# A change to a kernel

A Trainium2 kernel in raw Bass. Each change is traced through the code before it is run; then its result is given, and at the end why.

## The inputs

From the reference program:

~~~python
kernel_name = 'mk_xattn_ffn_d1_seqx_r4_6b7252'
~~~

The reference program's inputs, by name, type and shape:

~~~text
x: float32 [2, 512, 1024]
ctx_4096: float32 [2, 1024, 1024]
L0_xattn_x1_scale: float32 [1]
L0_xattn_x1_zp: float32 [1]
L0_xattn_x2_scale: float32 [1]
L0_xattn_x2_zp: float32 [1]
L0_ffn_gate_w: float32 [8, 1024]
L0_ffn_base_w: float32 [1024, 1024]
L0_ffn_base_b: float32 [1024]
L0_ffn_lora_A: float32 [8, 16, 1024]
L0_ffn_lora_B: float32 [8, 1024, 16]
~~~

## The kernel

This version passes the check below. Parts that the changes do not touch are left out, as marked.

~~~python
from contextlib import ExitStack
import concourse.bass as bass
# ... lines 3 to 9 stand in the diff
P = 128
HALF = 512
QMAX = 255.0
CENTRE = 128.0
ROUND = 1.5 * 2.0 ** 23
EPS = 1e-5
SCALING = 2.0
RING = 5
def xattn_ffn(nc, x, ctx, scales, w_t, ag_t, b_t, base_b, out):
    NB, S, D = x.shape
    S2 = ctx.shape[1]
    TILES = NB * S // P
    TPB = S // P
    KT = D // P
    CT = S2 // P
    AG = ag_t.shape[1] // KT
    ER = b_t.shape[0]
    E = AG - ER
    R = ER // E
    assert ER == P and D == 2 * HALF and CT == KT
    x_d = x.rearrange("b (t p) d -> (b t) p d", p=P)
    out_d = out.rearrange("b (t p) d -> (b t) p d", p=P)
    ctx_d = ctx.rearrange("b (k p) d -> (b k) p d", p=P)
    w_d = w_t.rearrange("(k p) o -> k p o", p=P)
    with ExitStack() as stack:
        def sb(name, shape, dt):
            return stack.enter_context(nc.sbuf_tensor(name, shape, dt))
        def psum(name, shape, dt=F32):
            return stack.enter_context(nc.psum_tensor(name, shape, dt))
        def sem(name):
# ... lines 40 to 46 stand in the diff
        ag_lo = sb("ag_lo", [P, KT, AG], F32R)
        b_hi = sb("b_hi", [P, D], F32R)
        b_lo = sb("b_lo", [P, D], F32R)
        y = sb("y", [P, D], F32)
# ... lines 51 to 65 stand in the diff
        lt_lo = sb("lt_lo", [P, P], F32R)
        q_in = sb("q_in", [P, 4], F32)
        q_rec = sb("q_rec", [P, 4], F32)
        q_d = sb("q_d", [P, 4], F32)
        q_ss = sb("q_ss", [P, 4], F32)
        stats = sb("stats", [P, 2, 6], F32)
        mv = sb("mv", [P, 2, TILES, 2], F32)
        ve = sb("ve", [P, 2, TILES], F32)
        ln_v = sb("ln_v", [P, 2, TILES], F32)
        r0 = sb("r0", [P, 2, TILES], F32)
        r_n = sb("r_n", [P, 2, TILES], F32)
        r_h = sb("r_h", [P, 2, TILES], F32)
        rstd = sb("rstd", [P, 2, TILES], F32)
        rowsum = sb("rowsum", [P, TILES], F32)
        rowfix = sb("rowfix", [P, TILES], F32)
        lg = sb("lg", [P, E], F32)
        top = sb("top", [P, 8], F32)
        top_i = sb("top_i", [P, 8], U32)
        top_f = sb("top_f", [P, 2], F32)
        ex = sb("ex", [P, 1], F32)
        den = sb("den", [P, 1], F32)
        wts = sb("wts", [P, 2], F32)
        hot = sb("hot", [P, 3, E], F32)
        ps_even = [psum(f"ps_even{h}", [P, HALF]) for h in range(2)]
        ps_odd = [psum(f"ps_odd{h}", [P, HALF]) for h in range(2)]
        ps_att = [psum(f"ps_att{h}", [P, HALF]) for h in range(2)]
        ps_t = psum("ps_t", [P, HALF])
        ps_g = psum("ps_g", [P, HALF])
# ... lines 94 to 103 stand in the diff
        consts = sem("consts")
        q_ready = sem("q_ready")
        dve_step = sem("dve_step")
        pool_step = sem("pool_step")
        var_ready = [sem(f"var_ready{i}") for i in range(2)]
        logv_ready = [sem(f"logv_ready{i}") for i in range(2)]
        r0_ready = [sem(f"r0_ready{i}") for i in range(2)]
        xn_ready = sem("xn_ready")
        xrelu_ready = sem("xrelu_ready")
        xround_ready = sem("xround_ready")
        c1_ready = sem("c1_ready")
        c1t_psum = sem("c1t_psum")
        c1t_ready = sem("c1t_ready")
        crelu_ready = sem("crelu_ready")
        cround_ready = sem("cround_ready")
        c2_ready = sem("c2_ready")
        csum_ready = sem("csum_ready")
        colsum_psum = sem("colsum_psum")
        zfix_ready = sem("zfix_ready")
        att_done = sem("att_done")
        att_taken = sem("att_taken")
        x1_ready = sem("x1_ready")
        y_ready = sem("y_ready")
        xb_ready = sem("xb_ready")
        yt_psum = sem("yt_psum")
        yhi_ready = sem("yhi_ready")
        ylo_ready = sem("ylo_ready")
        ag_hi_ready = sem("ag_hi_ready")
        ag_ready = sem("ag_ready")
        whi_ready = sem("whi_ready")
        wlo_ready = sem("wlo_ready")
        bhi_ready = sem("bhi_ready")
        blo_ready = sem("blo_ready")
        ag_done = sem("ag_done")
        top_ready = sem("top_ready")
        ex_ready = sem("ex_ready")
        loww_ready = sem("loww_ready")
        lowt_psum = sem("lowt_psum")
        lthi_ready = sem("lthi_ready")
        ltlo_ready = sem("ltlo_ready")
# ... lines 144 to 163 stand in the diff
                if i >= RING:
                    kind, k = loads[i - RING]
                    if kind == "c":
                        sp.wait_ge(c2_ready, k + 1)
                    elif kind == "w":
                        sp.wait_ge(wlo_ready, k + 1)
                    elif kind == "a":
                        sp.wait_ge(ag_ready, 1)
                    else:
                        sp.wait_ge(blo_ready, 1)
                kind, k = key
# ... lines 175 to 196 stand in the diff
                    sp.wait_ge(out_ready, 2 * t + h + 1)
                    sp.dma_start(out_d[t][:, cols], x_sb[:, t, cols]).then_inc(stored, 16)
            sp.wait_ge(stored, 32 * TILES)
        @block.gpsimd
        def _(pool):
            steps = [0]
            def chain(ins):
                steps[0] += 1
                ins.then_inc(pool_step, 1)
                pool.wait_ge(pool_step, steps[0])
            chain(pool.memset(ident_f[:, :], 0.0))
# ... lines 208 to 216 stand in the diff
                pool.wait_ge(cround_ready, k + 1)
                if k >= CT:
# ... lines 219 to 232 stand in the diff
                pool.tensor_tensor(x_sb[:, t, :], x_sb[:, t, :], zfix[:, :], ALU.add).then_inc(x1_ready, 1)
            def add_bias(t):
                if t == 0:
                    pool.wait_ge(bias_in, 16)
                pool.wait_ge(y_ready, t + 1)
# ... lines 238 to 252 stand in the diff
        @block.scalar
        def _(act):
            def first_guess(ln, t):
                act.wait_ge(var_ready[ln], t + 1)
                act.activation(ln_v[:, ln, t:t + 1], ve[:, ln, t:t + 1], ACT.Ln).then_inc(logv_ready[ln], 1)
                act.wait_ge(logv_ready[ln], t + 1)
                act.activation(r0[:, ln, t:t + 1], ln_v[:, ln, t:t + 1], ACT.Exp,
                               scale=-0.5).then_inc(r0_ready[ln], 1)
            def relu_x(t):
                act.wait_ge(q_ready, 1)
                act.wait_ge(xn_ready, t + 1)
                act.activation(xq[:, t % 2, :], xq[:, t % 2, :], ACT.Relu, bias=q_in[:, 1:2],
                               scale=q_rec[:, 0:1]).then_inc(xrelu_ready, 1)
            def integers_x(t):
                act.wait_ge(xround_ready, t + 1)
                if t >= 2:
# ... lines 269 to 281 stand in the diff
                act.activation(slot(("c", k)), slot(("c", k)), ACT.Relu, bias=q_in[:, 3:4],
                               scale=q_rec[:, 2:3]).then_inc(crelu_ready, 1)
            def zero_point_columns(b):
                act.wait_ge(colsum_psum, b + 1)
                if b == 1:
# ... lines 287 to 292 stand in the diff
                arrived(act, ("w", k))
                act.activation(w_hi[:, k, :], slot(("w", k)), ACT.Copy).then_inc(whi_ready, 1)
            def split_b_hi():
                arrived(act, ("b", 0))
                act.activation(b_hi[:, :], slot(("b", 0)), ACT.Copy).then_inc(bhi_ready, 1)
            def split_ag_hi():
                arrived(act, ("a", 0))
                act.activation(ag_hi[:, :, :].rearrange("p k n -> p (k n)"), slot(("a", 0)), ACT.Copy).then_inc(ag_hi_ready, 1)
            def split_y_hi(t, g):
# ... lines 302 to 308 stand in the diff
                act.activation(ex[:, :], top[:, 0:1], ACT.Exp, bias=top[:, 1:2], scale=-1.0).then_inc(ex_ready, 1)
            def split_low_hi(t):
                act.wait_ge(lowt_psum, t + 1)
                if t >= 1:
                    act.wait_ge(ffn_done, t)
                act.activation(lt_hi[:, :], low_t, ACT.Copy).then_inc(lthi_ready, 1)
# ... lines 315 to 328 stand in the diff
            relu_context(6)
            integers_x(2)
            relu_context(7)
            first_guess(0, 3)
# ... lines 333 to 340 stand in the diff
            split_w_hi(1)
            split_y_hi(0, 0)
# ... lines 343 to 379 stand in the diff
            def chain(ins):
                steps[0] += 1
                ins.then_inc(dve_step, 1)
                dve.wait_ge(dve_step, steps[0])
            def quant_constants():
                dve.wait_ge(q_loaded, 64)
                dve.reciprocal(q_rec[:, :], q_in[:, :]).then_inc(q_ready, 1)
                chain(dve.tensor_scalar(q_d[:, :], q_in[:, :], -1.0, CENTRE, ALU.mult, ALU.add))
                chain(dve.tensor_tensor(ss, q_in[:, 0:1], q_in[:, 2:3], ALU.mult))
                chain(dve.tensor_tensor(ssd1, ss, q_d[:, 1:2], ALU.mult))
                chain(dve.tensor_tensor(ssd2, ss, q_d[:, 3:4], ALU.mult))
                dve.tensor_scalar(ssdd, ssd1, q_d[:, 3:4], float(S2), ALU.mult, ALU.mult).then_inc(q_ready, 1)
            def variance(ln, t):
                if ln == 0:
                    dve.wait_ge(x_in[t], 16)
                else:
                    dve.wait_ge(x1_ready, t + 1)
                for h in range(2):
                    ins = dve.bn_stats(stats[:, h, :], x_sb[:, t, h * HALF:(h + 1) * HALF])
                    chain(ins)
                chain(dve.bn_aggr(mv[:, ln, t, :], stats[:, :, :].rearrange("p a b -> p (a b)")))
                dve.tensor_scalar(ve[:, ln, t:t + 1], mv[:, ln, t, 1:2], EPS, None, ALU.add).then_inc(var_ready[ln], 1)
            def sharpen(ln, t):
                v, r = ve[:, ln, t:t + 1], r0[:, ln, t:t + 1]
                dve.wait_ge(r0_ready[ln], t + 1)
                chain(dve.scalar_tensor_tensor(out=r_n[:, ln, t:t + 1], in0=r, scalar=r, in1=v,
                                               op0=ALU.mult, op1=ALU.mult))
                chain(dve.tensor_scalar(r_h[:, ln, t:t + 1], r_n[:, ln, t:t + 1], -0.5, 1.5, ALU.mult, ALU.add))
                chain(dve.tensor_tensor(rstd[:, ln, t:t + 1], r_h[:, ln, t:t + 1], r, ALU.mult))
            def normalise_x(t):
                sharpen(0, t)
                if t >= 2:
                    dve.wait_ge(c1_ready, t - 1)
                dve.tensor_scalar(xq[:, t % 2, :], x_sb[:, t, :], mv[:, 0, t, 0:1], rstd[:, 0, t:t + 1],
                                  ALU.subtract, ALU.mult).then_inc(xn_ready, 1)
            def round_x(t):
                dve.wait_ge(xrelu_ready, t + 1)
                dve.tensor_scalar(xq[:, t % 2, :], xq[:, t % 2, :], QMAX, ROUND, ALU.min,
                                  ALU.add).then_inc(xround_ready, 1)
            def round_context(k):
                dve.wait_ge(crelu_ready, k + 1)
                dve.tensor_scalar(slot(("c", k)), slot(("c", k)), QMAX, ROUND, ALU.min,
                                  ALU.add).then_inc(cround_ready, 1)
            def add_attention(t):
                dve.wait_ge(att_done, t + 1)
                if t == 0:
                    dve.wait_ge(q_ready, 2)
                for h in range(2):
                    cols = slice(h * HALF, (h + 1) * HALF)
# ... lines 429 to 434 stand in the diff
                    dve.wait_ge(yt_psum, 2 * t)
                dve.tensor_scalar(y[:, :], x_sb[:, t, :], mv[:, 1, t, 0:1], rstd[:, 1, t:t + 1],
                                  ALU.subtract, ALU.mult).then_inc(y_ready, 1)
# ... lines 438 to 444 stand in the diff
                dve.wait_ge(whi_ready, k + 1)
                dve.tensor_tensor(w_lo[:, k, :], slot(("w", k)), w_hi[:, k, :].bitcast(F32),
                                  ALU.subtract).then_inc(wlo_ready, 1)
            def split_ag_lo():
                dve.wait_ge(ag_hi_ready, 1)
                dve.tensor_tensor(ag_lo[:, :, :].rearrange("p k n -> p (k n)"), slot(("a", 0)),
                                  ag_hi[:, :, :].rearrange("p k n -> p (k n)").bitcast(F32),
                                  ALU.subtract).then_inc(ag_ready, 1)
            def split_b_lo():
                dve.wait_ge(bhi_ready, 1)
                dve.tensor_tensor(b_lo[:, :], slot(("b", 0)), b_hi[:, :].bitcast(F32),
                                  ALU.subtract).then_inc(blo_ready, 1)
            def top_logits(t):
                dve.wait_ge(ag_done, t + 1)
                chain(dve.tensor_copy(lg[:, :], ps_g[:, ER:AG]))
                dve.max(top[:, :], lg[:, :]).then_inc(top_ready, 1)
                dve.wait_ge(top_ready, t + 1)
                chain(dve.max_index(top_i[:, :], top[:, :], lg[:, :]))
                chain(dve.tensor_copy(top_f[:, :], top_i[:, 0:2]))
            def weigh_low(t):
                dve.wait_ge(ex_ready, t + 1)
                chain(dve.tensor_scalar(den[:, :], ex[:, :], 1.0, 1.0 / SCALING, ALU.add, ALU.mult))
                chain(dve.reciprocal(wts[:, 0:1], den[:, :]))
                chain(dve.tensor_tensor(wts[:, 1:2], wts[:, 0:1], ex[:, :], ALU.mult))
                for i in range(2):
                    chain(dve.tensor_scalar(hot[:, i, :], iota[:, :], top_f[:, i:i + 1], wts[:, i:i + 1],
                                            ALU.is_equal, ALU.mult))
                chain(dve.tensor_tensor(hot[:, 2, :], hot[:, 0, :], hot[:, 1, :], ALU.add))
                if t >= 1:
                    dve.wait_ge(lowt_psum, t)
                dve.tensor_tensor(low_w[:, :].rearrange("p (e r) -> p e r", e=E),
                                  ps_g[:, 0:ER].rearrange("p (e r) -> p e r", e=E),
                                  hot[:, 2, :].unsqueeze(2).broadcast_to([P, E, R]), ALU.mult).then_inc(loww_ready, 1)
            def split_low_lo(t):
                dve.wait_ge(lthi_ready, t + 1)
                dve.tensor_tensor(lt_lo[:, :], low_t, lt_hi[:, :].bitcast(F32), ALU.subtract).then_inc(ltlo_ready, 1)
            def finish_tile(t):
                dve.wait_ge(ffn_done, t + 1)
                dve.wait_ge(xb_ready, t + 1)
                dve.wait_ge(rowfix_ready, t + 1)
                for h in range(2):
                    cols = slice(h * HALF, (h + 1) * HALF)
# ... lines 487 to 566 stand in the diff
            def wait_t_bank():
                if t_bank_free[0] is not None:
                    pe.wait_ge(*t_bank_free[0])
            def transpose_c1(t):
# ... lines 571 to 595 stand in the diff
                                    start=(k == 0), stop=(k == CT - 1))
                if k == CT - 1:
                    ins.then_inc(att_done, 1)
# ... lines 599 to 612 stand in the diff
            def low_and_gate(t):
                pe.wait_ge(ylo_ready, 2 * t + 2)
                if t == 0:
                    pe.wait_ge(ag_ready, 1)
                else:
                    pe.wait_ge(ltlo_ready, t)
                for k in range(KT):
                    h, l = yt_hi[:, t % 2, k, :], yt_lo[:, t % 2, k, :]
                    pe.matmul(ps_g[:, 0:AG], h, ag_hi[:, k, :], start=(k == 0), stop=False)
                    pe.matmul(ps_g[:, 0:AG], h, ag_lo[:, k, :], start=False, stop=False)
                    ins = pe.matmul(ps_g[:, 0:AG], l, ag_hi[:, k, :], start=False, stop=(k == KT - 1))
                ins.then_inc(ag_done, 1)
            def base(t, k):
                if t == 0:
                    pe.wait_ge(wlo_ready, k + 1)
                if k == 0:
                    if t == 0:
                        pe.wait_ge(zfix_ready, 2)
                    elif t == 1:
                        pe.wait_ge(att_taken, 2 * TPB)
                    else:
                        pe.wait_ge(out_ready, 2 * (t - 1))
                for a, b in ((yt_hi, w_hi), (yt_hi, w_lo), (yt_lo, w_hi)):
                    for h in range(2):
                        pe.matmul(ffn_bank[t % 2][h][:, :], a[:, t % 2, k, :], b[:, k, h * HALF:(h + 1) * HALF],
                                  start=(k == 0 and a is yt_hi and b is w_hi), stop=False)
            def transpose_low(t):
                pe.wait_ge(loww_ready, t + 1)
                pe.transpose(low_t, low_w[:, :], ident_f[:, :]).then_inc(lowt_psum, 1)
            def lora(t):
                pe.wait_ge(ltlo_ready, t + 1)
                if t == 0:
                    pe.wait_ge(blo_ready, 1)
                for h in range(2):
                    cols = slice(h * HALF, (h + 1) * HALF)
                    bank = ffn_bank[t % 2][h][:, :]
                    pe.matmul(bank, lt_hi[:, :], b_hi[:, cols], start=False, stop=False)
# ... lines 650 to 656 stand in the diff
                attention(0, k)
                attention(1, k)
                column_sums_of(k)
            transpose_c1(2)
            transpose_c1(3)
            for k in range(CT):
                attention(2, k)
            for k in range(CT):
                attention(3, k)
            transpose_y(0, 0)
            transpose_y(0, 1)
            for t in range(TILES):
# ... lines 669 to 683 stand in the diff
                    for k in range(CT):
                        attention(t + TPB - 1, k)
_SCALES = ("L0_xattn_x1_scale", "L0_xattn_x1_zp", "L0_xattn_x2_scale", "L0_xattn_x2_zp")
def kernel(**inputs):
    import numpy as _np
    import concourse.bacc as _bacc
    from concourse import mybir as _mybir
    from concourse.bass_utils import run_bass_kernel_spmd as _run
    x = _np.ascontiguousarray(inputs["x"])
    d = x.shape[-1]
    gate_w = _np.asarray(inputs["L0_ffn_gate_w"])
    lora_a = _np.asarray(inputs["L0_ffn_lora_A"]).reshape(-1, d)
    lora_b = _np.asarray(inputs["L0_ffn_lora_B"])
    ag = _np.concatenate([lora_a, gate_w]).T.reshape(d // P, P, -1).transpose(1, 0, 2).reshape(P, -1)
    laid = {"in_x": x, "in_ctx": inputs["ctx_4096"]}
    for name in _SCALES:
        laid["in_" + name] = inputs[name]
    laid["in_w_t"] = _np.asarray(inputs["L0_ffn_base_w"]).T
    laid["in_ag_t"] = ag
    laid["in_b_t"] = lora_b.transpose(0, 2, 1).reshape(-1, lora_b.shape[1])
    laid["in_base_b"] = inputs["L0_ffn_base_b"]
    laid = {name: _np.ascontiguousarray(a) for name, a in laid.items()}
    nc = _bacc.Bacc("TRN2", target_bir_lowering=False, num_devices=1)
    aps = {name: nc.dram_tensor(name, a.shape, _mybir.dt.from_np(a.dtype), kind="ExternalInput").ap()
           for name, a in laid.items()}
    out = nc.dram_tensor("out_x", x.shape, _mybir.dt.float32, kind="ExternalOutput").ap()
    xattn_ffn(nc, aps["in_x"], aps["in_ctx"], [aps["in_" + n] for n in _SCALES], aps["in_w_t"], aps["in_ag_t"],
# ... lines 711 to 713 left out
~~~

## The check

Each version is built for the chip and then run in the instruction-level simulator with its race detector on. The run must end, and the outputs must be finite and agree with the reference within bounds. A version can fail by a data race, a semaphore race, a deadlock, NaN or inf, wrong values, a read of memory that it has not written, or a refusal by the build. The simulator fills memory that was never written with NaN and refuses most reads of bytes that still belong to an earlier tile.

## Change 1, to the kernel above

~~~diff
--- before.py
+++ after.py
@@ -3,7 +3,7 @@
 from concourse import mybir
 F32 = mybir.dt.float32
 F32R = mybir.dt.float32r
-BF16 = mybir.dt.bfloat16
+F16 = mybir.dt.float16
 U32 = mybir.dt.uint32
 ALU = mybir.AluOpType
 ACT = mybir.ActivationFunctionType
@@ -40,7 +40,7 @@
             return stack.enter_context(nc.semaphore(name))
         x_sb = sb("x_sb", [P, TILES, D], F32)
         ring = sb("ring", [P, RING, KT * AG], F32)
-        c2 = sb("c2", [P, CT, D], BF16)
+        c2 = sb("c2", [P, CT, D], F16)
         w_hi = sb("w_hi", [P, KT, D], F32R)
         w_lo = sb("w_lo", [P, KT, D], F32R)
         ag_hi = sb("ag_hi", [P, KT, AG], F32R)
@@ -51,15 +51,14 @@
         yt_hi = sb("yt_hi", [P, 2, KT, P], F32R)
         yt_lo = sb("yt_lo", [P, 2, KT, P], F32R)
         xq = sb("xq", [P, 2, D], F32)
-        c1 = sb("c1", [P, 2, D], BF16)
-        c1t = sb("c1t", [P, 4, KT, P], BF16)
+        c1 = sb("c1", [P, 2, D], F16)
+        c1t = sb("c1t", [P, 4, KT, P], F16)
         zfix = sb("zfix", [P, D], F32)
         bias = sb("bias", [P, D], F32)
-        csum = sb("csum", [P, D], F32R)
+        csum = sb("csum", [P, D], F16)
         ident_f = sb("ident_f", [P, P], F32)
-        ident_b = sb("ident_b", [P, P], BF16)
-        ones_b = sb("ones_b", [P, P], BF16)
-        ones_r = sb("ones_r", [P, P], F32R)
+        ident_h = sb("ident_h", [P, P], F16)
+        ones = sb("ones", [P, P], F16)
         iota = sb("iota", [P, E], F32)
         low_w = sb("low_w", [P, ER], F32)
         lt_hi = sb("lt_hi", [P, P], F32R)
@@ -94,10 +93,13 @@
         ffn_bank = [ps_even, ps_odd]
         def att_bank(t):
             return ps_odd if t < TPB and t % 2 else ps_att
-        ps_tb = ps_t[:, :].bitcast(BF16)
+        def y_bank(t, g):
+            return ps_g if (t, g) == (0, 1) else ps_t
+        ps_th = ps_t[:, :].bitcast(F16)
         low_t = ps_g[:, 256:256 + P]
         x_in = [sem(f"x_in{t}") for t in range(TILES)]
         ring_in = [sem(f"ring_in{r}") for r in range(RING)]
+        spare_in = [sem(f"spare_in{k}") for k in range(TILES - TPB)]
         q_loaded = sem("q_loaded")
         bias_in = sem("bias_in")
         stored = sem("stored")
@@ -144,20 +146,26 @@
         ffn_done = sem("ffn_done")
         rowfix_ready = sem("rowfix_ready")
         out_ready = sem("out_ready")
+        SPARE = TILES - TPB
         ss, ssd1, ssd2, ssdd = (q_ss[:, i:i + 1] for i in range(4))
-        loads = [("c", k) for k in range(CT)] + [("a", 0)] + [("w", k) for k in range(KT)] + [("b", 0)] \
+        loads = [("c", k) for k in range(SPARE, CT)] + [("a", 0)] + [("w", k) for k in range(KT)] + [("b", 0)] \
             + [("c", CT + k) for k in range(CT)]
         at = {key: i for i, key in enumerate(loads)}
         def slot(key):
+            if key not in at:
+                return x_sb[:, TPB + key[1], :]
             return ring[:, at[key] % RING, 0:(KT * AG if key[0] == "a" else D)]
         def arrived(eng, key):
+            if key not in at:
+                eng.wait_ge(spare_in[key[1]], 16)
+                return
             eng.wait_ge(ring_in[at[key] % RING], 16 * (at[key] // RING + 1))
         block = stack.enter_context(nc.Block())
         @block.sync
         def _(sp):
-            for i, s in enumerate(scales):
-                sp.dma_start(q_in[:, i:i + 1], s.rearrange("(a b) -> a b", a=1).broadcast_to([P, 1])).then_inc(q_loaded, 16)
             def load_x(t):
+                if t >= TPB:
+                    sp.wait_ge(c2_ready, t - TPB + 1)
                 sp.dma_start(x_sb[:, t, :], x_d[t]).then_inc(x_in[t], 16)
             def load_ring(key):
                 i = at[key]
@@ -175,22 +183,30 @@
                 src = ctx_d[k] if kind == "c" else w_d[k] if kind == "w" else ag_t if kind == "a" else b_t
                 sp.dma_start(slot(key), src).then_inc(ring_in[i % RING], 16)
             load_x(0)
+            for i, s in enumerate(scales):
+                sp.dma_start(q_in[:, i:i + 1],
+                             s.rearrange("(a b) -> a b", a=1).broadcast_to([P, 1])).then_inc(q_loaded, 16)
             load_x(1)
             for k in range(CT):
-                load_ring(("c", k))
+                if k < SPARE:
+                    sp.dma_start(slot(("c", k)), ctx_d[k]).then_inc(spare_in[k], 16)
+                else:
+                    load_ring(("c", k))
                 if k == 3:
                     load_x(2)
-                if k == 5:
+                if k == 6:
                     load_x(3)
             load_ring(("a", 0))
             for k in range(KT):
                 load_ring(("w", k))
             load_ring(("b", 0))
             sp.dma_start(bias[:, :], base_b.rearrange("(a d) -> a d", a=1).broadcast_to([P, D])).then_inc(bias_in, 16)
-            for t in range(TPB, TILES):
-                load_x(t)
+            load_x(4)
+            load_x(5)
             for k in range(CT):
                 load_ring(("c", CT + k))
+            load_x(6)
+            load_x(7)
             for t in range(TILES):
                 for h in range(2):
                     cols = slice(h * HALF, (h + 1) * HALF)
@@ -208,9 +224,8 @@
             pool.affine_select(out=ident_f[:, :], in_=ident_f[:, :], compare_op=ALU.not_equal, fill=1.0, base=0,
                                pattern=[[-1, P]], channel_multiplier=1).then_inc(consts, 1)
             pool.wait_ge(consts, 1)
-            pool.tensor_copy(ident_b[:, :], ident_f[:, :]).then_inc(consts, 1)
-            pool.memset(ones_b[:, :], 1.0).then_inc(consts, 1)
-            pool.memset(ones_r[:, :].bitcast(F32), 1.0).then_inc(consts, 1)
+            pool.tensor_copy(ident_h[:, :], ident_f[:, :]).then_inc(consts, 1)
+            pool.memset(ones[:, :], 1.0).then_inc(consts, 1)
             for e in range(E):
                 pool.memset(iota[:, e:e + 1], float(e)).then_inc(consts, 1)
             def finish_context(k):
@@ -219,14 +234,6 @@
                     pool.wait_ge(att_done, TPB)
                 pool.tensor_scalar(c2[:, k % CT, :], slot(("c", k)), -(ROUND + CENTRE), 1.0,
                                    ALU.add, ALU.mult).then_inc(c2_ready, 1)
-            def sum_context():
-                pool.wait_ge(c2_ready, 2 * CT)
-                for k in range(1, CT):
-                    a = c2[:, 0, :] if k == 1 else csum[:, :].bitcast(F32)
-                    ins = pool.tensor_tensor(csum[:, :], a, c2[:, k, :], ALU.add)
-                    if k < CT - 1:
-                        chain(ins)
-                ins.then_inc(csum_ready, 1)
             def add_zfix(t):
                 pool.wait_ge(att_taken, 2 * t + 2)
                 pool.wait_ge(zfix_ready, 2 * (t // TPB) + 2)
@@ -238,15 +245,13 @@
                 pool.tensor_tensor(x_sb[:, t, :], x_sb[:, t, :], bias[:, :], ALU.add).then_inc(xb_ready, 1)
             for k in range(CT):
                 finish_context(k)
-            for t in range(TPB):
+            for t in range(1, TPB):
                 add_zfix(t)
             add_bias(0)
-            add_bias(1)
             for k in range(CT):
                 finish_context(CT + k)
-            sum_context()
-            add_bias(2)
-            add_bias(3)
+                if k in (2, 4, 6):
+                    add_bias(k // 2)
             for t in range(TPB, TILES):
                 add_zfix(t)
                 add_bias(t)
@@ -269,13 +274,14 @@
                     act.wait_ge(c1t_psum, t - 1)
                 act.activation(c1[:, t % 2, :], xq[:, t % 2, :], ACT.Copy, bias=-(ROUND + CENTRE),
                                accum_out=rowsum[:, t:t + 1]).then_inc(c1_ready, 1)
+            def zero_point_row(t):
                 act.wait_ge(c1_ready, t + 1)
                 act.mul(rowfix[:, t:t + 1], rowsum[:, t:t + 1], ssd2).then_inc(rowfix_ready, 1)
             def take_c1t(t):
                 act.wait_ge(c1t_psum, t + 1)
                 if t >= 4:
                     act.wait_ge(att_done, t - 3)
-                act.activation(c1t[:, t % 4].rearrange("p k m -> p (k m)"), ps_tb, ACT.Copy).then_inc(c1t_ready, 1)
+                act.activation(c1t[:, t % 4].rearrange("p k m -> p (k m)"), ps_th, ACT.Copy).then_inc(c1t_ready, 1)
             def relu_context(k):
                 act.wait_ge(q_ready, 1)
                 arrived(act, ("c", k))
@@ -287,6 +293,8 @@
                     act.wait_ge(x1_ready, TPB)
                 for h in range(2):
                     bank = ps_even[h] if b == 0 else ps_att[h]
+                    if b == 0 and h == 0:
+                        act.wait_ge(q_ready, 2)
                     act.activation(zfix[:, h * HALF:(h + 1) * HALF], bank[:, :], ACT.Identity, bias=ssdd,
                                    scale=ssd1).then_inc(zfix_ready, 1)
             def split_w_hi(k):
@@ -302,7 +310,7 @@
                 act.wait_ge(yt_psum, 2 * t + g + 1)
                 if t >= 2:
                     act.wait_ge(ffn_done, t - 1)
-                act.activation(yt_hi[:, t % 2, 4 * g:4 * g + 4, :].rearrange("p k m -> p (k m)"), ps_t[:, :],
+                act.activation(yt_hi[:, t % 2, 4 * g:4 * g + 4, :].rearrange("p k m -> p (k m)"), y_bank(t, g)[:, :],
                                ACT.Copy).then_inc(yhi_ready, 1)
             def exp_gate(t):
                 act.wait_ge(top_ready, t + 1)
@@ -315,14 +323,14 @@
             act.preload_act_table_set("natural_log_exp_and_others")
             first_guess(0, 0)
             relu_x(0)
+            relu_context(0)
             first_guess(0, 1)
+            integers_x(0)
             relu_x(1)
-            integers_x(0)
-            take_c1t(0)
-            relu_context(0)
+            relu_context(1)
+            relu_context(2)
             integers_x(1)
-            take_c1t(1)
-            for k in range(1, 6):
+            for k in range(3, 6):
                 relu_context(k)
             first_guess(0, 2)
             relu_x(2)
@@ -333,8 +341,8 @@
             relu_x(3)
             take_c1t(2)
             integers_x(3)
+            zero_point_columns(0)
             take_c1t(3)
-            zero_point_columns(0)
             split_ag_hi()
             split_w_hi(0)
             first_guess(1, 0)
@@ -343,37 +351,33 @@
             split_y_hi(0, 1)
             for k in range(2, KT):
                 split_w_hi(k)
+                if k == 4:
+                    first_guess(1, 1)
             split_b_hi()
-            exp_gate(0)
-            first_guess(1, 1)
-            split_y_hi(1, 0)
-            split_low_hi(0)
-            split_y_hi(1, 1)
-            for k in range(CT):
-                relu_context(CT + k)
-            exp_gate(1)
-            first_guess(1, 2)
-            split_y_hi(2, 0)
-            split_low_hi(1)
-            split_y_hi(2, 1)
-            first_guess(0, 4)
-            relu_x(4)
-            integers_x(4)
-            take_c1t(4)
-            zero_point_columns(1)
-            for t in range(2, TILES):
+            for t in range(TPB):
+                zero_point_row(t)
+            for t in range(TILES):
                 exp_gate(t)
                 if t + 1 < TILES:
-                    first_guess(1, t + 1)
                     split_y_hi(t + 1, 0)
                 split_low_hi(t)
                 if t + 1 < TILES:
                     split_y_hi(t + 1, 1)
-                if t + 3 < TILES:
-                    first_guess(0, t + 3)
-                    relu_x(t + 3)
-                    integers_x(t + 3)
-                    take_c1t(t + 3)
+                if 1 <= t <= TPB:
+                    take_c1t(t + TPB - 1)
+                if t + 2 < TILES and t + 2 != TPB:
+                    first_guess(1, t + 2)
+                if t < 2:
+                    for k in range(CT // 2):
+                        relu_context(CT + t * CT // 2 + k)
+                if t == 2:
+                    zero_point_columns(1)
+                    first_guess(1, t + 2)
+                if t < TPB:
+                    first_guess(0, t + TPB)
+                    relu_x(t + TPB)
+                    integers_x(t + TPB)
+                    zero_point_row(t + TPB)
         @block.vector
         def _(dve):
             steps = [0]
@@ -429,6 +433,21 @@
                     ins = dve.scalar_tensor_tensor(out=x_sb[:, t, cols], in0=att_bank(t)[h][:, :], scalar=ss,
                                                    in1=x_sb[:, t, cols], op0=ALU.mult, op1=ALU.add)
                     ins.then_inc(att_taken, 1)
+            def add_zfix(t):
+                dve.wait_ge(zfix_ready, 2)
+                dve.wait_ge(att_taken, 2 * t + 2)
+                dve.tensor_tensor(x_sb[:, t, :], x_sb[:, t, :], zfix[:, :], ALU.add).then_inc(x1_ready, 1)
+            def take_c1t(t):
+                dve.wait_ge(c1t_psum, t + 1)
+                dve.tensor_copy(c1t[:, t % 4].rearrange("p k m -> p (k m)"), ps_th).then_inc(c1t_ready, 1)
+            def sum_context():
+                for k in range(1, CT):
+                    dve.wait_ge(c2_ready, CT + k + 1)
+                    a = c2[:, 0, :] if k == 1 else csum[:, :]
+                    ins = dve.tensor_tensor(csum[:, :], a, c2[:, k, :], ALU.add)
+                    if k < CT - 1:
+                        chain(ins)
+                ins.then_inc(csum_ready, 1)
             def normalise_x1(t):
                 sharpen(1, t)
                 if t >= 1:
@@ -438,7 +457,7 @@
             def split_y_lo(t, g):
                 dve.wait_ge(yhi_ready, 2 * t + g + 1)
                 ks = slice(4 * g, 4 * g + 4)
-                dve.tensor_tensor(yt_lo[:, t % 2, ks, :].rearrange("p k m -> p (k m)"), ps_t[:, :],
+                dve.tensor_tensor(yt_lo[:, t % 2, ks, :].rearrange("p k m -> p (k m)"), y_bank(t, g)[:, :],
                                   yt_hi[:, t % 2, ks, :].rearrange("p k m -> p (k m)").bitcast(F32),
                                   ALU.subtract).then_inc(ylo_ready, 1)
             def split_w_lo(k):
@@ -487,80 +506,77 @@
                     dve.scalar_tensor_tensor(out=x_sb[:, t, cols], in0=ffn_bank[t % 2][h][:, :],
                                              scalar=rowfix[:, t:t + 1], in1=x_sb[:, t, cols],
                                              op0=ALU.add, op1=ALU.add).then_inc(out_ready, 1)
+            variance(0, 0)
             quant_constants()
-            variance(0, 0)
             normalise_x(0)
             variance(0, 1)
             round_x(0)
+            round_context(0)
             normalise_x(1)
+            round_context(1)
             round_x(1)
-            for k in range(4):
-                round_context(k)
+            take_c1t(0)
+            round_context(2)
+            take_c1t(1)
+            round_context(3)
             variance(0, 2)
             round_context(4)
             round_context(5)
             normalise_x(2)
-            variance(0, 3)
             round_x(2)
             round_context(6)
+            variance(0, 3)
+            round_context(7)
             normalise_x(3)
-            round_context(7)
             round_x(3)
             add_attention(0)
-            add_attention(1)
+            add_zfix(0)
             split_ag_lo()
             variance(1, 0)
+            add_attention(1)
             split_w_lo(0)
             normalise_x1(0)
-            add_attention(2)
             split_w_lo(1)
             split_y_lo(0, 0)
             split_y_lo(0, 1)
+            add_attention(2)
             split_w_lo(2)
+            split_w_lo(3)
+            variance(1, 1)
             add_attention(3)
-            for k in range(3, KT):
+            split_w_lo(4)
+            normalise_x1(1)
+            for k in range(5, KT):
                 split_w_lo(k)
             split_b_lo()
-            top_logits(0)
-            variance(1, 1)
-            weigh_low(0)
-            normalise_x1(1)
-            split_y_lo(1, 0)
-            split_low_lo(0)
-            split_y_lo(1, 1)
-            finish_tile(0)
-            for k in range(CT):
-                round_context(CT + k)
-            top_logits(1)
-            variance(1, 2)
-            weigh_low(1)
-            normalise_x1(2)
-            split_y_lo(2, 0)
-            split_low_lo(1)
-            split_y_lo(2, 1)
-            variance(0, 4)
-            normalise_x(4)
-            round_x(4)
-            finish_tile(1)
-            for t in range(2, TILES):
-                if t + 2 < TILES:
+            for t in range(TILES):
+                if 1 < t and t + 2 < TILES:
                     add_attention(t + 2)
-                if t + 1 < TILES:
-                    variance(1, t + 1)
                 top_logits(t)
-                if t + 3 < TILES:
-                    variance(0, t + 3)
                 weigh_low(t)
                 if t + 1 < TILES:
-                    normalise_x1(t + 1)
                     split_y_lo(t + 1, 0)
                 split_low_lo(t)
                 if t + 1 < TILES:
                     split_y_lo(t + 1, 1)
-                if t + 3 < TILES:
-                    normalise_x(t + 3)
-                    round_x(t + 3)
-                finish_tile(t)
+                if t >= 1:
+                    finish_tile(t - 1)
+                if t + 2 < TILES and t + 2 != TPB:
+                    variance(1, t + 2)
+                    normalise_x1(t + 2)
+                if t < 2:
+                    for k in range(CT // 2):
+                        round_context(CT + t * CT // 2 + k)
+                if t == 1:
+                    sum_context()
+                if t == 2:
+                    variance(1, t + 2)
+                    normalise_x1(t + 2)
+                if t < TPB:
+                    variance(0, t + TPB)
+                    normalise_x(t + TPB)
+                    round_x(t + TPB)
+            finish_tile(TILES - 1)
         @block.tensor
         def _(pe):
             t_bank_free = [None]
@@ -571,25 +587,27 @@
                 wait_t_bank()
                 pe.wait_ge(c1_ready, t + 1)
                 for k in range(KT):
-                    ins = pe.transpose(ps_tb[:, k * P:(k + 1) * P], c1[:, t % 2, k * P:(k + 1) * P], ident_b[:, :])
+                    ins = pe.transpose(ps_th[:, k * P:(k + 1) * P], c1[:, t % 2, k * P:(k + 1) * P], ident_h[:, :])
                 ins.then_inc(c1t_psum, 1)
                 t_bank_free[0] = (c1t_ready, t + 1)
             def transpose_y(t, g):
-                wait_t_bank()
+                if y_bank(t, g) is ps_t:
+                    wait_t_bank()
                 pe.wait_ge(y_ready, t + 1)
                 for k in range(4 * g, 4 * g + 4):
-                    ins = pe.transpose(ps_t[:, (k % 4) * P:(k % 4 + 1) * P], y[:, k * P:(k + 1) * P], ident_f[:, :])
+                    ins = pe.transpose(y_bank(t, g)[:, (k % 4) * P:(k % 4 + 1) * P], y[:, k * P:(k + 1) * P], ident_f[:, :])
                 ins.then_inc(yt_psum, 1)
-                t_bank_free[0] = (ylo_ready, 2 * t + g + 1)
+                if y_bank(t, g) is ps_t:
+                    t_bank_free[0] = (ylo_ready, 2 * t + g + 1)
             def attention(t, k):
                 pe.wait_ge(c2_ready, CT * (t // TPB) + k + 1)
                 if k == 0:
                     pe.wait_ge(c1t_ready, t + 1)
                     if 2 <= t < TPB:
                         pe.wait_ge(att_taken, 2 * t - 2)
-                    if t == TPB:
+                    if t == TPB + 1:
                         pe.wait_ge(zfix_ready, 4)
-                    if t > TPB:
+                    elif t >= TPB:
                         pe.wait_ge(att_taken, 2 * t)
                 for h in range(2):
                     ins = pe.matmul(att_bank(t)[h][:, :], c1t[:, t % 4, k, :], c2[:, k, h * HALF:(h + 1) * HALF],
@@ -599,14 +617,14 @@
             def column_sums(b):
                 if b == 1:
                     pe.wait_ge(csum_ready, 1)
-                    pe.wait_ge(att_taken, 2 * TPB)
+                    pe.wait_ge(att_taken, 2 * TPB + 2)
                     for h in range(2):
-                        ins = pe.matmul(ps_att[h][:, :], ones_r[:, :], csum[:, h * HALF:(h + 1) * HALF],
+                        ins = pe.matmul(ps_att[h][:, :], ones[:, :], csum[:, h * HALF:(h + 1) * HALF],
                                         start=True, stop=True)
                     ins.then_inc(colsum_psum, 1)
             def column_sums_of(k):
                 for h in range(2):
-                    ins = pe.matmul(ps_even[h][:, :], ones_b[:, :], c2[:, k, h * HALF:(h + 1) * HALF],
+                    ins = pe.matmul(ps_even[h][:, :], ones[:, :], c2[:, k, h * HALF:(h + 1) * HALF],
                                     start=(k == 0), stop=(k == CT - 1))
                 if k == CT - 1:
                     ins.then_inc(colsum_psum, 1)
@@ -650,7 +668,7 @@
                     pe.matmul(bank, lt_hi[:, :], b_lo[:, cols], start=False, stop=False)
                     ins = pe.matmul(bank, lt_lo[:, :], b_hi[:, cols], start=False, stop=True)
                 ins.then_inc(ffn_done, 1)
-            pe.wait_ge(consts, 4)
+            pe.wait_ge(consts, 3)
             transpose_c1(0)
             transpose_c1(1)
             for k in range(CT):
@@ -669,15 +687,15 @@
                 low_and_gate(t)
                 for k in range(KT):
                     base(t, k)
-                    if t + 1 < TILES and k == 3:
+                    if t + 1 < TILES and k == 1:
                         transpose_y(t + 1, 0)
-                    if t + 1 < TILES and k == 5:
+                    if k == 3:
+                        transpose_low(t)
+                    if t + 1 < TILES and k == 4:
                         transpose_y(t + 1, 1)
-                    if k == 4:
-                        transpose_low(t)
                     if k == 6 and 1 <= t <= TPB:
                         transpose_c1(t + TPB - 1)
-                    if k == 6 and t == 1:
+                    if k == 3 and t == 2:
                         column_sums(1)
                 lora(t)
                 if 1 <= t <= TPB:
~~~

### Trace

1. Hunks in order.
- `BF16` becomes `F16`: `c2`, `c1`, `c1t`, `ident_h`, `ones`, `ps_th`. `csum` goes from F32R to F16; `ones_r` is removed.
- `y_bank(0, 1)` is `ps_g`. New `spare_in`, `SPARE`; context tiles 0..3 land in `x_sb[:, 4..7]`; `loads` is shortened.
- SP: load order changed; `load_x(t)` for t ≥ 4 waits on `c2_ready`.
- Pool: one `consts` increment fewer; `sum_context` and `add_zfix(0)` leave; `add_bias` is interleaved.
- ACT: `zero_point_row` split off, `q_ready` wait added, `take_c1t(0)` and `take_c1t(1)` leave, new loop.
- DVE: new `add_zfix`, `take_c1t`, `sum_context`; new loop.
- PE: `consts` 4→3, changed `attention` and `column_sums` waits, transposes moved.

2. Sizes. `load_x(4)`..`load_x(7)` and `attention(0..3)` give TILES = 8, TPB = 4, CT = KT = 8, SPARE = 4.

3. Ring. `loads` indices: c4..c7 = 0..3, a = 4, w0..w7 = 5..12, b = 13, c8..c15 = 14..21. Slot reuse follows `loads[i - RING]`: w0 waits `c2_ready` ≥ 5, w4 waits `ag_ready`, c8 waits `wlo_ready` ≥ 5, c12 waits `blo_ready`, c13 waits `c2_ready` ≥ 9. `load_x(4)` overwrites c0's slot after `c2_ready` ≥ 1, Pool's last read; `load_x(7)` needs ≥ 4. Closed by `sp.wait_ge(c2_ready, t - TPB + 1)`.

4. `consts`. Increments: `affine_select`, `ident_h` copy, `ones` memset, then the iota memsets. The threshold 3 covers the first three, as 4 covered four.

5. fp16 `csum`. `round_context` clamps to 0..255 and `finish_context` subtracts 128, so `c2` holds integers in −128..127. Eight terms stay within ±1024, exact in fp16 (integers to 2048). The matmul `ones` × `csum` accumulates fp32 in PSUM. Values are unchanged. Is a 16-bit running sum refused? Each step is a plain `tensor_tensor` add with no accumulator output; the Trainium skill does not say that such an output is barred.

6. New engine operands. DVE `tensor_copy` reads `ps_th` from PSUM; the Trainium skill (PSUM — Partial Sum Buffer) allows VectorE reads of any dtype at element alignment, and a 2-byte transpose writes its input dtype. `ps_g` is [128, 512] fp32, matching four 128-column transposes. Legal.

7. Semaphores with two producers. `c1t_ready`: DVE gives 1 and 2, ACT gives 3 onward. `transpose_c1(2)` waits `c1t_ready` ≥ 2 through `wait_t_bank`, and ACT's `take_c1t(2)` waits `c1t_psum` ≥ 3, so the increments are ordered. `x1_ready`: DVE `add_zfix(0)` gives 1; Pool `add_zfix(1)` waits `att_taken` ≥ 4, incremented by `add_attention(1)`. Before that DVE runs `variance(1, 0)`, which waits `x1_ready` ≥ 1. No Pool increment can exist then, so the value 1 is DVE's.

8. `q_ready`. ACT `zero_point_columns(0)` now waits ≥ 2 for `ssdd` and `ssd1`. `zero_point_row` reads `ssd2` after that wait; `ssd2` was chained before the second increment. `rowsum[t]` is covered by `c1_ready` ≥ t+1.

9. `ps_g` as y bank. `transpose_y(0, 1)` is its first write. `low_and_gate(0)` waits `ylo_ready` ≥ 2, after DVE's read, which itself followed `yhi_ready` ≥ 2. `transpose_y(1, 0)` waits (`ylo_ready`, 1) for `ps_t`. ACT may read `ps_g` while DVE reads `ps_t`: different banks.

10. Early `normalise_x1`. `normalise_x1(t)` waits `yt_psum` ≥ 2t. `normalise_x1(1)` needs both tile-0 transposes, issued before the PE loop. In DVE trip t, `normalise_x1(t + 2)` needs 2t+4, given by `transpose_y(t + 1, 1)` at PE trip t, k = 4, already implied by `split_y_lo(t + 1, 1)`. `add_bias(t)` writes `x_sb` only after `y_ready` ≥ t+1.

11. Trip 0, deadlock question. PE k=1 `transpose_y(1, 0)` needs `y_ready` 2; k=3 `transpose_low(0)` needs `weigh_low(0)`, which comes after `split_b_lo` on DVE; that needs only ACT's `split_b_hi` and the b load (`wlo_ready` ≥ 4). PE's `base(0, k)` waits do not block DVE. `variance(1, 2)` needs Pool `add_zfix(2)`, after `add_attention(2)`. `round_context(8..11)`: loads need `wlo_ready` ≤ 8. `variance(0, 4)`: `load_x(4)` is issued before the c8 load. Pool `finish_context(8)` needs `att_done` ≥ 4. No cycle.

12. Trip 1. Pool order: fc8, fc9, fc10, `add_bias(1)`, fc11, fc12, `add_bias(2)`, fc13, fc14, `add_bias(3)`, fc15. `add_bias(2)` needs `y_ready` 3 (DVE trip 0). `add_bias(3)` needs `y_ready` 4 from `normalise_x1(3)`, placed before `sum_context` in trip 1. The c13..c15 loads need `c2_ready` 9..11, met from fc8..fc10. `finish_tile(0)` needs `lora(0)`, `xb_ready` 1, `rowfix_ready` 1. ACT `take_c1t(4)` needs PE k=6 of trip 1, which needs `c1_ready` 5 (trip 0) and `ylo_ready` 6 from `split_y_lo(2, 1)`. `sum_context` at k=1 waits `c2_ready` ≥ 10, covering `c2[:, 0]` and `c2[:, 1]`; the last waits 16. `load_x(6)` follows the c15 load and is needed only in trip 2.

13. Trip 2. `attention(4)` ends PE trip 1, waiting `att_taken` ≥ 8. DVE `add_attention(4)` opens trip 2 and gives 10. `column_sums(1)` at k=3 waits `csum_ready` and `att_taken` ≥ 10, so `ps_att` is free. PE needs `weigh_low(2)` there, which follows. ACT `zero_point_columns(1)` waits `colsum_psum` 2 and `x1_ready` ≥ 4 before overwriting `zfix`. It comes after `take_c1t(5)` (PE k=6, `c1_ready` 6, `ylo_ready` 8), none needing `zfix`. Pool `add_zfix(4)` (`att_taken` 10, `zfix_ready` 4) gives `x1_ready` 5; DVE `variance(1, 4)`, ACT `first_guess(1, 4)`, `normalise_x1(4)` follow. For `ps_att`, `attention(5)` waits only `zfix_ready` ≥ 4, which implies `att_taken` ≥ 10.

14. FFN banks and last trips. `base(t, 0)` waits `out_ready` ≥ 2(t−1), that is `finish_tile(t - 2)`, run in DVE trip t−1 after `ffn_done` t−1. `add_attention(5..7)` open trips 3..5, after `attention` at the end of PE trips 2..4; their `att_taken` waits 12 and 14 are met. Pool `add_bias(t)` needs `normalise_x1(t)` in trip t−2, which needs `add_zfix(t)` just before it on Pool. `finish_tile(7)` closes with `out_ready` 16.

15. `ps_g` in the loop. `low_and_gate(t + 1)` waits `ltlo_ready` ≥ t+1, after ACT's and DVE's reads of `low_t`. `transpose_low(t)` waits `loww_ready`, after DVE's last read of the gate columns. `yt_hi` reuse keeps `ffn_done` ≥ t−1. `ex` is rewritten after `top_ready`, which DVE gives after the chained reads in `weigh_low(t - 1)`. `c2` is rewritten after `att_done` ≥ 4; `column_sums_of` matmuls precede `attention(3)`, and the Trainium skill (TensorE: Matmul & The Clock Gate) states that matmuls complete in program order.

16. Weighing. No race, cycle or value change was found. SBUF shrinks. The riskiest new accesses are the reuse of `x_sb[:, 4..7]`, closed by `sp.wait_ge(c2_ready, t - TPB + 1)`, and `ps_att` shared by `attention(4)` and `column_sums(1)`, closed by `pe.wait_ge(att_taken, 2 * TPB + 2)`. The residual risk is a builder objection to the fp16 `csum`. The version is expected to pass.

Verdict before the run: it passes the check (chance of passing: 80 in 100).

### Result

The version passed the check.

## Why change 1 passed

A near version deadlocked:

~~~text
DeadlockException: Deadlock detected!
simulate(): machine quiescent with 64 timeline(s) still parked — deadlock:
  core 0 I-1440: parked on SemWait { wait: SyncWait { sync_type: semaphore, id: 145, ant_name: Some("y_ready"), wait_mode: sem_ge_imm, wait_value: Some(2), wait_reg: None }, receive_overhead_ns: 29 }
  core 0 I-1461: parked on DeviceAc
~~~

From that version to this one:

~~~diff
--- before.py
+++ after.py
@@ -350,7 +350,8 @@
             split_y_hi(0, 0)
             split_y_hi(0, 1)
-            first_guess(1, 1)
             for k in range(2, KT):
                 split_w_hi(k)
+                if k == 4:
+                    first_guess(1, 1)
             split_b_hi()
             for t in range(TPB):
~~~

The tightest place is ACT's position of `first_guess(1, 1)` among the weight splits. It waits `var_ready[1]` ≥ 2, given by DVE's `variance(1, 1)`. On DVE that call follows `split_w_lo(2)` and `split_w_lo(3)`, which wait `whi_ready` ≥ 3 and ≥ 4. The rule comes from the code: a wait blocks its engine's stream, so ACT must issue `split_w_hi(3)` before `first_guess(1, 1)`. `if k == 4: first_guess(1, 1)` places it after five `whi_ready` increments. That also covers `split_w_lo(4)`, which needs 5 and precedes `normalise_x1(1)`. Placement at k = 3 looks sufficient by count; not run.

The near version called it before `for k in range(2, KT)`, with `whi_ready` at 2. ACT waited for `variance(1, 1)`, while DVE waited at `split_w_lo(2)` for 3. `normalise_x1(1)` never ran, so `y_ready` stayed at 1. The message shows I-1440 parked on `y_ready` ≥ 2, a victim of the cycle. It is likely PE's `transpose_y(1, 0)`, since `base(0, 1)` needs only `wlo_ready` ≥ 2. Pool's `add_bias(1)` waits on the same value, but Pool would stop earlier, at `add_zfix(3)`, which needs `add_attention(3)`. The pass is a simulator result; the chip was not run.

The trace in hindsight. The forecast was right, carried by steps 11 to 14, whose counts recount correctly, but the trace never examined `first_guess(1, 1)`, the call that separates pass from deadlock. Step 10 tested `normalise_x1(1)` against `yt_psum` alone and skipped the `r0_ready` wait in `sharpen`. Step 11 is false in "needs only ACT's `split_b_hi` and the b load": ACT reaches `split_b_hi` past `first_guess(1, 1)`, which needs `var_ready[1]` ≥ 2 and so `whi_ready` ≥ 4 on DVE. Step 2 inferred the sizes from call indices. Step 5 is wrong to give the whole clamp to `round_context`: its `ALU.min` with `QMAX` sets only the upper bound, and the lower bound comes from `ACT.Relu` in `relu_context`; the range −128..127 stands. The result settles the doubt of steps 5 and 16: the build accepted the fp16 `csum`, and values stayed within bounds.

To carry over. When a raw Bass change moves a call that waits on another engine, list every wait that engine passes before its increment, and check that the waiting engine has already issued those increments that these waits need from it, directly or through other engines.
